# Attention output bias moved from PE matmuls to a VectorE add, with the evacuation of the output-projection tiles handed from ScalarE to VectorE

A Trainium2 kernel in raw Bass, reviewed for correctness before it was run.

## The reference

~~~python
import numpy as np
import jax
import jax.numpy as jnp
def _softmax(x, axis=-1):
    return jax.nn.softmax(x, axis=axis)
def _gelu(x):
    return jax.nn.gelu(x, approximate=True)
def _silu(x):
    return jax.nn.silu(x)
def _sigmoid(x):
    return jax.nn.sigmoid(x)
def _layernorm(x, axis=-1, eps=1e-05):
    m = jnp.mean(x, axis=axis, keepdims=True)
    v = jnp.var(x, axis=axis, keepdims=True)
    return (x - m) / jnp.sqrt(v + eps)
def _scatter_add(tgt, idx, src, axis=0):
    return tgt.at[idx].add(src)
def _segment_sum(src, seg, n):
    return jax.ops.segment_sum(src, seg, n)
kernel_name = 'mk_gps_d1_gnn_r16_cd2c35'
def setup_inputs(seed: int=0):
    np.random.seed(seed)
    _w = jnp.asarray
    def _rec_inputs():
        import jax
        import jax.numpy as jnp
        _gk = jax.random.key(seed)
        x = -0.0002117 + 1 * jax.random.normal(jax.random.fold_in(_gk, 1), (625, 1024), jnp.float32)
        src = jax.random.randint(jax.random.fold_in(_gk, 2), (20000,), 0, 625, jnp.int32)
        dst = jnp.minimum((625 * jax.random.uniform(jax.random.fold_in(_gk, 3), (20000,)) ** 2.0).astype(jnp.int32), 9999)
        _o = jnp.argsort(dst, stable=True)
        src = src[_o]
        dst = dst[_o]
        return (x, src, dst)
    x, src, dst = _rec_inputs()
    def _L0_gnn_setup():
        import jax, jax.numpy as jnp
        import numpy as np
        N_NODES = 25000
        N_EDGES = 25000
        D = 1024
        def _sage_layer(h, edge_src, edge_dst, deg_inv, W_self, W_neigh, b):
            msg = h[edge_src]
            agg = jax.ops.segment_sum(msg, edge_dst, num_segments=h.shape[0])
            mean = agg * deg_inv[:, None]
            return h @ W_self + mean @ W_neigh + b
        key = jax.random.key(seed)
        ks = jax.random.split(key, 8)
        s = 1.0 / np.sqrt(D)
        return {'x': jax.random.normal(ks[0], (N_NODES, D), dtype=jnp.float32), 'edge_src': jax.random.randint(ks[1], (N_EDGES,), 0, N_NODES, dtype=jnp.int32), 'edge_dst': jax.random.randint(ks[2], (N_EDGES,), 0, N_NODES, dtype=jnp.int32), 'W_self0': jax.random.normal(ks[3], (D, D), dtype=jnp.float32) * s, 'W_neigh0': jax.random.normal(ks[4], (D, D), dtype=jnp.float32) * s, 'b0': jnp.zeros((D,), dtype=jnp.float32), 'W_self1': jax.random.normal(ks[5], (D, D), dtype=jnp.float32) * s, 'W_neigh1': jax.random.normal(ks[6], (D, D), dtype=jnp.float32) * s, 'b1': jnp.zeros((D,), dtype=jnp.float32)}
    _L0_gnn_all = _L0_gnn_setup()
    _L0_gnn_in = {k: v for k, v in _L0_gnn_all.items() if k in ('W_self0', 'W_neigh0', 'b0', 'W_self1', 'W_neigh1', 'b1')}
    del _L0_gnn_all
    def _L0_mix_setup():
        import jax, jax.numpy as jnp
        import numpy as np
        B, T, DIM, H, DH = (4, 256, 1024, 16, 64)
        key = jax.random.key(seed)
        ks = jax.random.split(key, 6)
        s = lambda fan_in: 1.0 / np.sqrt(fan_in)
        x = jax.random.normal(ks[0], (B, T, DIM), dtype=jnp.float32)
        Wq = jax.random.uniform(ks[1], (DIM, H * DH), jnp.float32, -s(DIM), s(DIM))
        Wk = jax.random.uniform(ks[2], (DIM, H * DH), jnp.float32, -s(DIM), s(DIM))
        Wv = jax.random.uniform(ks[3], (DIM, H * DH), jnp.float32, -s(DIM), s(DIM))
        Wo = jax.random.uniform(ks[4], (H * DH, DIM), jnp.float32, -s(H * DH), s(H * DH))
        bo = jax.random.uniform(ks[5], (DIM,), jnp.float32, -s(H * DH), s(H * DH))
        return {'x': x, 'Wq': Wq, 'Wk': Wk, 'Wv': Wv, 'Wo': Wo, 'bo': bo}
    _L0_mix_all = _L0_mix_setup()
    _L0_mix_in = {k: v for k, v in _L0_mix_all.items() if k in ('Wq', 'Wk', 'Wv', 'Wo', 'bo')}
    del _L0_mix_all
    def _L0_ffn_setup():
        import jax, jax.numpy as jnp
        import numpy as np
        D = 1024
        F = 1024
        E = 8
        K = 2
        B, T = (2, 128)
        def _moe_forward(x, router_w, w1, w2, shared_gate_up, shared_down, shared_gate_w):
            b, t, d = x.shape
            xf = x.reshape(-1, d)
            n = xf.shape[0]
            logits = xf @ router_w
            probs = jax.nn.softmax(logits, axis=-1)
            topw, topi = jax.lax.top_k(probs, K)
            combine = jnp.zeros((n, E), dtype=probs.dtype).at[jnp.arange(n)[:, None], topi].add(topw)
            h = jax.nn.silu(jnp.einsum('nd,edf->nef', xf, w1))
            ye = jnp.einsum('nef,efd->ned', h, w2)
            routed = jnp.einsum('ne,ned->nd', combine, ye)
            gu = xf @ shared_gate_up
            gate, up = (gu[:, :F], gu[:, F:])
            shared = jax.nn.silu(gate) * up @ shared_down
            shared = jax.nn.sigmoid(xf @ shared_gate_w) * shared
            return (routed + shared).reshape(b, t, d)
        key = jax.random.key(seed)
        ks = jax.random.split(key, 7)
        std = 0.02
        x = jax.random.normal(ks[0], (B, T, D), dtype=jnp.float32)
        router_w = jax.random.normal(ks[1], (D, E), dtype=jnp.float32) * std
        w1 = jax.random.normal(ks[2], (E, D, F), dtype=jnp.float32) * std
        w2 = jax.random.normal(ks[3], (E, F, D), dtype=jnp.float32) * std
        shared_gate_up = jax.random.normal(ks[4], (D, 2 * F), dtype=jnp.float32) * std
        shared_down = jax.random.normal(ks[5], (F, D), dtype=jnp.float32) * std
        shared_gate_w = jax.random.normal(ks[6], (D, 1), dtype=jnp.float32) * std
        return {'x': x, 'router_w': router_w, 'w1': w1, 'w2': w2, 'shared_gate_up': shared_gate_up, 'shared_down': shared_down, 'shared_gate_w': shared_gate_w}
    _L0_ffn_all = _L0_ffn_setup()
    _L0_ffn_in = {k: v for k, v in _L0_ffn_all.items() if k in ('router_w', 'w1', 'w2', 'shared_gate_up', 'shared_down', 'shared_gate_w')}
    del _L0_ffn_all
    return {'x': x, 'src': src, 'dst': dst, 'L0_gnn_W_self0': _L0_gnn_in['W_self0'], 'L0_gnn_W_neigh0': _L0_gnn_in['W_neigh0'], 'L0_gnn_b0': _L0_gnn_in['b0'], 'L0_gnn_W_self1': _L0_gnn_in['W_self1'], 'L0_gnn_W_neigh1': _L0_gnn_in['W_neigh1'], 'L0_gnn_b1': _L0_gnn_in['b1'], 'L0_mix_Wq': _L0_mix_in['Wq'], 'L0_mix_Wk': _L0_mix_in['Wk'], 'L0_mix_Wv': _L0_mix_in['Wv'], 'L0_mix_Wo': _L0_mix_in['Wo'], 'L0_mix_bo': _L0_mix_in['bo'], 'L0_ffn_router_w': _L0_ffn_in['router_w'], 'L0_ffn_w1': _L0_ffn_in['w1'], 'L0_ffn_w2': _L0_ffn_in['w2'], 'L0_ffn_shared_gate_up': _L0_ffn_in['shared_gate_up'], 'L0_ffn_shared_down': _L0_ffn_in['shared_down'], 'L0_ffn_shared_gate_w': _L0_ffn_in['shared_gate_w']}
def reference(x, src, dst, L0_gnn_W_self0, L0_gnn_W_neigh0, L0_gnn_b0, L0_gnn_W_self1, L0_gnn_W_neigh1, L0_gnn_b1, L0_mix_Wq, L0_mix_Wk, L0_mix_Wv, L0_mix_Wo, L0_mix_bo, L0_ffn_router_w, L0_ffn_w1, L0_ffn_w2, L0_ffn_shared_gate_up, L0_ffn_shared_down, L0_ffn_shared_gate_w):
    import jax
    import jax.numpy as jnp
    def _L0_gnn_ref(x, edge_src, edge_dst, W_self0, W_neigh0, b0, W_self1, W_neigh1, b1):
        import jax, jax.numpy as jnp
        import numpy as np
        N_NODES = 25000
        N_EDGES = 25000
        D = 1024
        def _sage_layer(h, edge_src, edge_dst, deg_inv, W_self, W_neigh, b):
            msg = h[edge_src]
            agg = jax.ops.segment_sum(msg, edge_dst, num_segments=h.shape[0])
            mean = agg * deg_inv[:, None]
            return h @ W_self + mean @ W_neigh + b
        N = x.shape[0]
        deg = jax.ops.segment_sum(jnp.ones_like(edge_dst, dtype=x.dtype), edge_dst, num_segments=N)
        deg_inv = 1.0 / jnp.maximum(deg, 1.0)
        h = jax.nn.relu(_sage_layer(x, edge_src, edge_dst, deg_inv, W_self0, W_neigh0, b0))
        out = _sage_layer(h, edge_src, edge_dst, deg_inv, W_self1, W_neigh1, b1)
        return out
    def _L0_mix_ref(x, Wq, Wk, Wv, Wo, bo):
        import jax, jax.numpy as jnp
        import numpy as np
        B, T, DIM, H, DH = (4, 256, 1024, 16, 64)
        b, t, _ = x.shape
        to_heads = lambda y: y.reshape(b, t, H, DH).transpose(0, 2, 1, 3)
        q = to_heads(x @ Wq)
        k = to_heads(x @ Wk)
        v = to_heads(x @ Wv)
        q = jax.nn.softmax(q, axis=-1) * DH ** (-0.5)
        k = jax.nn.softmax(k, axis=-2)
        context = jnp.einsum('bhnd,bhne->bhde', k, v)
        attn = jnp.einsum('bhnd,bhde->bhne', q, context)
        attn = attn.transpose(0, 2, 1, 3).reshape(b, t, H * DH)
        return attn @ Wo + bo
    def _L0_ffn_ref(x, router_w, w1, w2, shared_gate_up, shared_down, shared_gate_w):
        import jax, jax.numpy as jnp
        import numpy as np
        D = 1024
        F = 1024
        E = 8
        K = 2
        B, T = (2, 128)
        def _moe_forward(x, router_w, w1, w2, shared_gate_up, shared_down, shared_gate_w):
            b, t, d = x.shape
            xf = x.reshape(-1, d)
            n = xf.shape[0]
            logits = xf @ router_w
            probs = jax.nn.softmax(logits, axis=-1)
            topw, topi = jax.lax.top_k(probs, K)
            combine = jnp.zeros((n, E), dtype=probs.dtype).at[jnp.arange(n)[:, None], topi].add(topw)
            h = jax.nn.silu(jnp.einsum('nd,edf->nef', xf, w1))
            ye = jnp.einsum('nef,efd->ned', h, w2)
            routed = jnp.einsum('ne,ned->nd', combine, ye)
            gu = xf @ shared_gate_up
            gate, up = (gu[:, :F], gu[:, F:])
            shared = jax.nn.silu(gate) * up @ shared_down
            shared = jax.nn.sigmoid(xf @ shared_gate_w) * shared
            return (routed + shared).reshape(b, t, d)
        return _moe_forward(x, router_w, w1, w2, shared_gate_up, shared_down, shared_gate_w)
    xn = _layernorm(x, axis=-1)
    x = x + _L0_gnn_ref(xn, src, dst, L0_gnn_W_self0, L0_gnn_W_neigh0, L0_gnn_b0, L0_gnn_W_self1, L0_gnn_W_neigh1, L0_gnn_b1) + _L0_mix_ref(xn[None], L0_mix_Wq, L0_mix_Wk, L0_mix_Wv, L0_mix_Wo, L0_mix_bo)[0]
    x = x + _L0_ffn_ref(_layernorm(x, axis=-1)[None], L0_ffn_router_w, L0_ffn_w1, L0_ffn_w2, L0_ffn_shared_gate_up, L0_ffn_shared_down, L0_ffn_shared_gate_w)[0]
    return x
_drawn_inputs = setup_inputs
def setup_inputs(seed=0):
    import zlib
    import numpy as np
    out = dict(_drawn_inputs(seed))
    spreads = {'L0_gnn_b0': (0.0, 0.1), 'L0_gnn_b1': (0.0, 0.1)}
    factors = {'L0_mix_Wq': 8.0,
     'L0_mix_Wk': 8.0,
     'L0_mix_Wv': 8.0,
     'L0_mix_Wo': 8.0,
     'L0_mix_bo': 3.876,
     'L0_ffn_shared_gate_w': 3.059}
    for name, (base, spread) in spreads.items():
        noise = np.random.default_rng([zlib.crc32(name.encode()), seed]).standard_normal(out[name].shape)
        drawn = base * np.exp(spread * noise) if base else spread * noise
        out[name] = jnp.asarray(drawn.astype(out[name].dtype))
    for name, factor in factors.items():
        out[name] = (out[name] * factor).astype(out[name].dtype)
    return out
~~~

## The kernel before

This version passed the check below.

Parts that the change does not touch are left out, as marked.

~~~python
import concourse.bass as bass
from concourse import mybir
from contextlib import ExitStack
def gps_layer(nc, x, src, dst, w_self0, w_neigh0, b0, w_self1, w_neigh1, b1,
              wq, wk, wv, wo, bo, router_w, w1, w2, gate_up, down, gate_w, out):
    f32, f32r, f16 = mybir.dt.float32, mybir.dt.float32r, mybir.dt.float16
    i32, u32 = mybir.dt.int32, mybir.dt.uint32
    ALU, ACT, AX = mybir.AluOpType, mybir.ActivationFunctionType, mybir.AxisListType
    N, D = x.shape
    E = src.shape[0]
    T = 125
    NT = N // T
    KF = D // 128
    HW = D // 2
    HK = KF // 2
    TP = 628
    TH = TP // 2
    LASTH = N - TH
    DH = 64
    HH = HW // DH
    X = router_w.shape[1]
    XP = X + 2
    B = 256
    BC = B // 128
    MAXB = X + (2 * N - X) // B + 1
    SLOTC = MAXB * BC
    CP = 125
    NC = E // CP
    NG = 5
    CG = NC // NG
    CB = 4
    GB = CG // CB
    OHB = 2
    GP = GB // OHB
    CD = (3, 2, 2, 2)
    DIGIT = 4096.0
    EPS = 1e-5
# ... lines 38 to 40 left out
    V, K, Q, O = halves(wv), halves(wk), halves(wq), halves(wo)
    N0, S0, N1, S1 = halves(w_neigh0), halves(w_self0), halves(w_neigh1), halves(w_self1)
    G, U, Dn = halves(gate), halves(up), halves(down)
    STREAM = [V[0], V[1], K[0], K[1], Q[0], Q[1], O[0], O[1], N0[0], S0[0], N0[1], S0[1],
# ... lines 45 to 48 left out
    RING = 4
    units = [("deg",)]
    KLAG = QLAG = 2
    Q_SPLITS = {0: (5, 0), 1: (5, 1), NT + 1: (6, 0), NT + 3: (6, 1)}
# ... lines 53 to 71 left out
    GEARLY = 2
# ... lines 73 to 80 left out
    XEP = [(s, f) for s in range(BC) for f in range(2)]
    block_units = ([("he", n) for n in range(KF // 2)] + [("xe+", s, f) for s, f in XEP[:-1]]
                   + [("y", 0, 0), ("xe+",) + XEP[-1]] + [("y", h, s) for h in range(2) for s in range(BC)][1:])
    BU = len(block_units) // RING
# ... lines 85 to 87 left out
    SIDE = 3
# ... lines 89 to 104 left out
    v_d = nc.dram_tensor("values", (N, D), f32, kind="Internal").ap()
    attn_d = nc.dram_tensor("attn_out", (N, D), f32, kind="Internal").ap()
    xn2_d = nc.dram_tensor("xn2_rows", (N, D), f32, kind="Internal").ap()
    slot_d = nc.dram_tensor("token_of_slot", (SLOTC * 128, 1), u32, kind="Internal").ap()
    y_d = nc.dram_tensor("expert_rows", (SLOTC * 128, D), f32, kind="Internal").ap()
# ... lines 110 to 114 left out
    with ctx:
        sem = lambda name: ctx.enter_context(nc.semaphore(name))
        BASE = (nc.sbuf_base + 31) // 32 * 32
        def at(name, offset, shape, dt):
            return nc.alloc_sbuf_tensor_at(name, shape, dt, offset=BASE + offset)
        HALF = KF * HW * 4
# ... lines 121 to 125 left out
        PAIR = 2 * KF * TP * 4
        RC = R2 + PAIR
        CS = (NT * TP * 4 + 31) // 32 * 32
        VS = (NT * TH * 4 + 31) // 32 * 32
        RCS = 2 * CS
        RG = RC + RCS
        RGS = NT * D * 4
        o_misc = RG + RGS
        w_hi = [at(f"w_hi{b}", o_w + 2 * b * HALF, [128, KF, HW], f32r) for b in range(2)]
        w_lo = [at(f"w_lo{b}", o_w + (2 * b + 1) * HALF, [128, KF, HW], f32r) for b in range(2)]
        w_raw = [at(f"w_raw{b}", o_raw + b * HALF // 2, [128, HK, HW], f32) for b in range(2)]
        xt_hi = at("xt_hi", R1, [128, KF, TP], f32r)
        xt_lo = at("xt_lo", R1 + PAIR // 2, [128, KF, TP], f32r)
        x1 = at("x1", R1, [T, NT, D], f32)
        part = at("part", R1 + R1S // 2, [T, NT, D], f32)
        gate_s = at("gate_s", R1 + R1S // 2, [128, HK, TP], f32)
        zrow = at("zrow", R1 + R1S // 2, [128, D], f32)
        xg = at("xg", R1 + R1S // 2 + HK * TP * 4, [128, BC, D], f32)
        TAIL = R2 + RGS
        k_tok = at("k_tok", R2, [T, NT, D], f32)
        at_lo = at("at_lo", R2, [128, KF, TP], f32r)
        k_exp = at("k_exp", TAIL, [128, 2, TP], f32)
        q_s = at("q_s", TAIL, [T, 2, HW], f32)
        o_s = at("o_s", TAIL, [T, 2, HW], f32)
        ctx_s = at("ctx_s", TAIL + 2 * TP * 4, [128, KF, 128], f32)
        q_t = [at("q_first", R2 + HK * TP * 4, [128, HK, TP], f32),
               at("q_second", TAIL + 2 * TP * 4 + KF * 512, [128, HK, TP], f32)]
        bias_o = at("bias_o", TAIL + 2 * TP * 4 + KF * 512, [1, 2, D], f32)
        t2_hi = at("t2_hi", R2, [128, KF, TP], f32r)
        t2_lo = at("t2_lo", R2 + PAIR // 2, [128, KF, TP], f32r)
        XE = KF * B * 4
        xe_hi = at("xe_hi", R2, [128, KF, B], f32r)
        xe_lo = at("xe_lo", R2 + XE, [128, KF, B], f32r)
        he_hi = at("he_hi", R2 + 2 * XE, [128, KF, B], f32r)
        he_lo = at("he_lo", R2 + 3 * XE, [128, KF, B], f32r)
        y_s = at("y_s", R2 + 4 * XE, [128, 2, HW], f32)
        c_hi = at("c_hi", RC, [T, NT, TP], f32r)
        c_lo = at("c_lo", RC + RCS // 2, [T, NT, TP], f32r)
        v_tok = at("v_tok", RG, [T, NT, D], f32)
        at_hi = at("at_hi", RG, [128, KF, TP], f32r)
        g_hi = at("g_hi", RG, [T, NT, HW], f32r)
        g_lo = at("g_lo", RG + RGS // 2, [T, NT, HW], f32r)
        y_g = [at("y_first", R1 + R1S // 2, [T, NT, D], f32), at("y_second", R2, [T, NT, D], f32)]
        assert R1S // 2 <= 4 * XE
        s_hi = at("s_hi", RC, [128, KF, TP], f32r)
        s_lo = at("s_lo", RC + PAIR // 2, [128, KF, TP], f32r)
        o_route = RC + PAIR
        x_s = at("x_s", RC, [T, NT, D], f32)
        c_f = at("c_f", R2, [T, NT, 2, TH], f32)
        cv = at("cv", R2 + CS, [T, NT, TH], f32)
        ch = at("ch", R2 + CS + VS, [T, NT, TH], i32)
        deg_s = at("deg_s", R2 + CS + 2 * VS, [T, 2, TH], f32)
# ... lines 178 to 241 left out
        ps = [ctx.enter_context(nc.psum_tensor(f"ps{n}", [128, 2, 512], f32)) for n in range(RING)]
        PS = lambda key: ps[slot(key)]
        side_banks = [ps[2][:, 1, :], ps[3][:, 0, :], ps[3][:, 1, :]]
        PB = lambda key: side_banks[slot(key) - RING] if slot(key) >= RING else ps[slot(key)][:, 0, :]
# ... lines 246 to 292 left out
            results += [("g1", h, i) for i in range(NT)]
        results += [("x2t", i, f) for i in range(NT) for f in range(2)]
        results += [("up", n) for n in range(KF)] + [("xe", s, f) for s in range(BC) for f in range(2)]
        nth = {key: n + 1 for n, key in enumerate(results)}
        R0 = len(results)
        block_results = [("he", n) for n in range(KF // 2)] + [("xe+", s, f) for s in range(BC) for f in range(2)]
        nth.update({key: R0 + n + 1 for n, key in enumerate(block_results)})
        BR = len(block_results)
        block = ctx.enter_context(nc.Block())
        @block.sync
        def _(sp):
            sp.dma_start(src_i[:, :], src.rearrange("(p c) -> p c", c=NC)).then_inc(idx_loaded, 16)
            sp.dma_start(dst_i[:, :], dst.rearrange("(p c) -> p c", c=NC)).then_inc(idx_loaded, 16)
            sp.dma_start(x_s[:, :, :], tok(x)).then_inc(x_loaded, 16)
            sp.dma_start(b0_s[:, :], b0.rearrange("(k p) -> p k", p=128),
                         allow_slow_non_contiguous=True).then_inc(b0_loaded, 16)
            def load(job, view):
                for s in range(2):
                    if job > 0:
                        sp.wait_ge(lo_done, 2 * (job - 1) + s + 1)
                    sp.dma_start(w_raw[s][:, :, :], view[:, s * HK:(s + 1) * HK, :]).then_inc(w_loaded[s], 16)
            for job in range(J_X):
                if job == J_O + 1:
                    sp.wait_ge(ready[slot(("at", KF - 1))], use(("at", KF - 1)) + 1)
                    sp.dma_start(bias_o[:, 0, :], bo.rearrange("(a n) -> a n", a=1)).then_inc(bias_loaded, 16)
                    sp.dma_start(bias_o[:, 1, :], b1.rearrange("(a n) -> a n", a=1)).then_inc(bias_loaded, 16)
                if job == J_L1 + 2:
                    sp.wait_ge(ready[slot(("h", KF - 1))], use(("h", KF - 1)) + 1)
                    sp.wait_ge(o_stored[0], 16 * NT)
                    sp.wait_ge(o_stored[1], 16 * NT)
                    sp.dma_start(x1[:, :, :], tok(x)).then_inc(x1_loaded, 16)
                    sp.dma_start(part[:, :, :], tok(attn_d)).then_inc(x1_loaded, 16)
                    sp.dma_start(rw_raw[:, :, 0:X], router_w.rearrange("(k p) e -> p k e", p=128)).then_inc(rw_loaded, 16)
                    sp.dma_start(rw_raw[:, :, X:X + 1], gate_w.rearrange("(k p) e -> p k e", p=128),
                                 allow_slow_non_contiguous=True).then_inc(rw_loaded, 16)
                if job == J_GU + 1:
                    sp.wait_ge(ln_done, 2 * NT)
                    sp.dma_start(tok(xn2_d), part[:, :, :]).then_inc(xn2_stored, 16)
                if job == J_Q:
                    sp.wait_ge(cnt_ready, NG)
                    for n in range(2):
                        sp.wait_ge(v_stored[n], 16 * NT)
                    sp.dma_start(v_tok[:, :, :], tok(v_d)).then_inc(v_loaded, 16)
                load(job, STREAM[job])
            sp.wait_ge(table_ready, 1)
            blocks = sp.value_load(table[0:1, 1, 0:1], min_val=1, max_val=MAXB - 1)
            with sp.Fori(0, blocks) as j:
                expert = sp.value_load(table[0:1, 0, bass.ds(j, 1)], min_val=0, max_val=X - 1)
                for i in range(4):
                    for s in range(2):
# ... lines 343 to 356 left out
        def _(pool):
# ... lines 358 to 383 left out
            nc.gpsimd.drain().then_inc(pads_set, 1)
            pool.wait_ge(ready[slot(("ctx", 1))], use(("ctx", 1)) + 1)
            nc.gpsimd.memset(q_t[0][:, :, N:TP], 0.0)
            nc.gpsimd.drain().then_inc(pads_set, 1)
            pool.wait_ge(ready[slot(("x1", 0, 0))], use(("x1", 0, 0)) + 1)
            nc.gpsimd.memset(as32(t2_hi[:, :, N:TP]), 0.0)
            nc.gpsimd.memset(as32(t2_lo[:, :, N:TP]), 0.0)
            nc.gpsimd.drain().then_inc(t2_padded, 1)
            pool.wait_ge(ready[slot(("x1", 1, NT - 1))], use(("x1", 1, NT - 1)) + 1)
            nc.gpsimd.iota(iota_m8[:, :], [[1, X]], base=-X, channel_multiplier=0, allow_small_or_imprecise_dtypes=True)
            nc.gpsimd.iota(iota_j[:, :], [[1, MAXB]], base=0, channel_multiplier=0, allow_small_or_imprecise_dtypes=True)
# ... lines 395 to 414 left out
            for s in range(BC):
                nc.gpsimd.indirect_dma_start(
                    out=xg[:, s, :], out_offset=None, in_=xn2_d,
                    in_offset=bass.IndirectOffsetOnAxis(ap=idx2[:, s:s + 1], axis=0)).then_inc(xg_loaded, 16)
            pool.wait_ge(ready[slot(("up", KF - 1))], use(("up", KF - 1)) + 1)
            pool.wait_ge(prod_done, KF)
            nc.gpsimd.memset(zrow[:, :], 0.0)
# ... lines 422 to 443 left out
        def _(act):
# ... lines 445 to 469 left out
            def hi_of(key, out_ap, in_ap, base=None):
                wait_unit(key, base)
                copy(out_ap, in_ap).then_inc(hi_out, 1)
            def normal_hi(i):
                for f in range(2):
                    hi_of(("xt", i, f), xt_hi[:, f * HK:(f + 1) * HK, i * T:(i + 1) * T],
                          PB(("xt", i, f))[:, 0:HK * T].rearrange("p (k t) -> p k t", t=T))
            def values(h, i):
# ... lines 478 to 480 left out
                if i:
                    act.wait_ge(v_stored[h], 16 * i)
                copy(v_s[:, h, :], PB(key)[0:T, :]).then_inc(v_copied, 1)
                act.wait_ge(v_copied, n + 1)
                nc.scalar.drain().then_inc(free[slot(key)], 1)
                act.dma_start(v_d[i * T:(i + 1) * T, h * HW:(h + 1) * HW], v_s[:, h, :]).then_inc(v_stored[h], 16)
            for g in range(NG):
                destinations(g, 0)
# ... lines 489 to 520 left out
            for n in range(NT):
                copy(c_hi[:, n, :], c_f[:, n, :, :].rearrange("p a b -> p (a b)")).then_inc(ch_done, 1)
            def keys_back(m):
                key = ("kt", m)
                wait_unit(key)
                copy(k_tok[:, 0:4, m * 128:(m + 1) * 128],
                     PS(key)[0:T, 0, :].rearrange("p (i n) -> p i n", i=4)).then_inc(kt_done, 1)
                copy(k_tok[:, 4, m * 128:(m + 1) * 128], PS(key)[0:T, 1, 0:128]).then_inc(kt_done, 1)
                act.wait_ge(kt_done, 2 * (m + 1))
                nc.scalar.drain().then_inc(free[slot(key)], 1)
            act.wait_ge(cl_done, NT)
            for m in range(KF + KLAG):
                if m < KF:
                    wait_unit(("k", m))
                    act.wait_ge(k_max, m + 1)
                    if m >= 2:
                        act.wait_ge(ready[slot(("kt", m - 2))], use(("kt", m - 2)) + 1)
                    nc.scalar.activation(k_exp[:, m % 2, 0:TH], PS(("k", m))[:, 0, 0:TH], ACT.Exp,
                                         bias=k_nm[:, m % 2:m % 2 + 1], accum_out=k_sum[:, m, 0:1])
                    nc.scalar.activation(k_exp[:, m % 2, TH:N], PS(("k", m))[:, 1, 0:LASTH], ACT.Exp,
                                         bias=k_nm[:, m % 2:m % 2 + 1], accum_out=k_sum[:, m, 1:2])
                    nc.scalar.drain().then_inc(k_expd, 1)
                    nc.scalar.drain().then_inc(free[slot(("k", m))], 1)
                if m >= KLAG:
                    keys_back(m - KLAG)
# ... lines 546 to 549 left out
            for m in range(2 * NT + QLAG):
                if m < 2 * NT:
                    act.wait_ge(q_sub, m + 1)
                    nc.scalar.activation(q_s[:, m % 2, :], q_s[:, m % 2, :], ACT.Exp).then_inc(q_expd, 1)
                if m >= QLAG:
                    n = m - QLAG
                    if n == 0:
                        act.wait_ge(pads_set, 2)
                    wait_unit(("qt", n))
                    copy(q_t[n // NT][:, :, n % NT * T:(n % NT + 1) * T],
                         PS(("qt", n))[:, 0, 0:HK * T].rearrange("p (k t) -> p k t", t=T)).then_inc(qt_done, 1)
                    act.wait_ge(qt_done, n + 1)
                    nc.scalar.drain().then_inc(free[slot(("qt", n))], 1)
                if m in Q_SPLITS:
                    split_hi(Q_SPLITS[m][0], quarters=Q_SPLITS[m][1:])
                if m == 2 * NT - 1:
                    for n in range(HK):
                        attention_hi(n)
            for n in range(HK, KF):
                attention_hi(n)
            for h in range(2):
                split_hi(J_O + h + 1)
                for i in range(NT):
                    n = h * NT + i
                    wait_unit(("o", h, i))
                    if n >= 2:
                        act.wait_ge(o_stored[n % 2], 16 * (n // 2))
                    copy(o_s[:, n % 2, :], PS(("o", h, i))[0:T, 0, :]).then_inc(free[slot(("o", h, i))], 1)
                    act.wait_ge(free[slot(("o", h, i))], use(("o", h, i)) + 1)
                    act.dma_start(attn_d[i * T:(i + 1) * T, h * HW:(h + 1) * HW],
                                  o_s[:, n % 2, :]).then_inc(o_stored[n % 2], 16)
            for h in range(2):
                split_hi(J_L0 + 2 * h + 1)
                for i in range(NT):
                    hi_of(("g0", h, i), g_hi[:, i, :], PS(("g0", h, i))[0:T, 0, :])
                split_hi(J_L0 + 2 * h + 2)
                for n in range(HK):
                    if h == 0 and n == 0:
                        act.wait_ge(o_stored[0], 16 * NT)
                        act.wait_ge(o_stored[1], 16 * NT)
                    act.wait_ge(h_relu, h * HK + n + 1)
                    hi_of(("h", h * HK + n), halved(t2_hi, h * HK + n), moving(("h", h * HK + n)))
            for h in range(2):
                split_hi(J_L1 + 2 * h + 1)
                for i in range(NT):
                    hi_of(("g1", h, i), g_hi[:, i, :], PS(("g1", h, i))[0:T, 0, :])
                split_hi(J_L1 + 2 * h + 2)
            act.wait_ge(rw_loaded, 32)
            copy(rw_hi[:, :, :], rw_raw[:, :, :]).then_inc(rwh_done, 1)
            def normal_hi_2(i):
                wait_unit(("x2t", i))
                for f in range(2):
                    copy(t2_hi[:, f * HK:(f + 1) * HK, i * T:(i + 1) * T],
# ... lines 603 to 612 left out
            wait_unit(("lg",))
            copy(lgT[:, :].rearrange("p (c n) -> p c n", c=2), PS(("lg",))[0:XP, :, 0:TH]).then_inc(lgT_done, 1)
            act.wait_ge(lgT_done, 1)
            nc.scalar.drain().then_inc(free[slot(("lg",))], 1)
            def gate(n):
                key = ("gt", n)
# ... lines 619 to 625 left out
                act.wait_ge(gate_done, n + 1)
                nc.scalar.drain().then_inc(free[slot(key)], 1)
            gate(0)
            act.wait_ge(lg_sub, 1)
# ... lines 630 to 647 left out
            for s in range(BC):
                act.dma_start(y_c[:, (MAXB - 1) * BC + s, 0:HW], zrow[:, 0:HW]).then_inc(y_stored[s], 16)
                act.dma_start(y_c[:, (MAXB - 1) * BC + s, HW:D], zrow[:, HW:D]).then_inc(y_rows, 16)
            with act.Fori(blocks, MAXB - 1) as j:
                for s in range(BC):
                    act.dma_start(y_block(j * BC + s, 0, D), zrow[:, :]).then_inc(y_rows, 16)
            with act.Fori(0, blocks) as j:
                for h in range(2):
                    split_hi(J_X + h + 1, j)
                    for n in range(h * HK // 2, (h + 1) * HK // 2):
# ... lines 658 to 660 left out
                        act.wait_ge(silu_done, j * (KF // 2) + (n + 1))
                        copy(he_hi[:, 2 * n:2 * n + 2, :].rearrange("p k n -> p (k n)"), PS(key)[:, 0, :]).then_inc(hi_out, 1)
                def rows_hi(s, f):
                    hi_of(("xe+", s, f), xe_hi[:, f * HK:(f + 1) * HK, s * 128:(s + 1) * 128],
# ... lines 665 to 667 left out
                for h in range(2):
                    split_hi(J_X + 2 + h + 1, j)
                    for s in range(BC):
                        key = ("y", h, s)
                        wait_unit(key, j)
                        act.wait_ge(y_stored[s], j * 32 + (16 * h + 16))
                        copy(y_s[:, s, :], PS(key)[:, 0, :]).then_inc(y_copied, 1)
                        act.wait_ge(y_copied, j * (2 * BC) + (h * BC + s + 1))
                        act.sem_inc(free[slot(key)], 1)
                        act.dma_start(y_block(j * BC + s, h * HW, (h + 1) * HW), y_s[:, s, :]).then_inc(y_stored[s], 16)
                        if h == s == 0:
                            rows_hi(*XEP[-1])
                act.sem_inc(y_rows, 16 * BC)
        @block.vector
        def _(dve):
            V_ = nc.vector
            def split_lo(job, base=None, quarters=(0, 1)):
                b = job % 2
                for s in quarters:
                    done = 2 * job + s + 1
                    dve.wait_ge(hi_done, done if base is None else base * 8 + done)
                    k = slice(s * HK, (s + 1) * HK)
                    V_.tensor_tensor(w_lo[b][:, k, :], w_raw[s][:, :, :], as32(w_hi[b][:, k, :]),
                                     ALU.subtract).then_inc(lo_done, 1)
            def lo_of(key, out_ap, in_ap, hi_ap, base=None):
                dve.wait_ge(hi_out, nth[key] if base is None else base * BR + nth[key])
                V_.tensor_tensor(out_ap, in_ap, as32(hi_ap), ALU.subtract).then_inc(lo_out, 1)
                dve.wait_ge(lo_out, nth[key] if base is None else base * BR + nth[key])
# ... lines 696 to 741 left out
            def unpack():
# ... lines 743 to 748 left out
                V_.drain().then_inc(cv_free, 1)
            dve.wait_ge(iotas_set, 1)
            def transposed_lo(key, lo, hi, i, f, w=T, base=None):
                at_ = (slice(None), slice(f * HK, (f + 1) * HK), slice(i * w, (i + 1) * w))
                lo_of(key, lo[at_], PB(key)[:, 0:HK * w].rearrange("p (k t) -> p k t", t=w), hi[at_], base)
            for g in range(NG):
# ... lines 755 to 759 left out
                if g:
                    dve.wait_ge(cv_ready, g)
                    unpack()
                else:
                    dve.wait_ge(consts_set, 1)
                    dve.wait_ge(x_loaded, 16)
                    moments(x_s[:, g, :])
                one_hots(g, 2)
# ... lines 768 to 775 left out
            for f in range(2):
                transposed_lo(("xt", NT - 1, f), xt_lo, xt_hi, NT - 1, f)
            dve.wait_ge(cv_ready, NG)
            unpack()
            V_.drain().then_inc(c_ready, 1)
            split_lo(J_K)
            wait_unit(("deg",))
            V_.tensor_scalar(deg_s[:, :, :], PS(("deg",))[0:T, :, 0:TH], 1.0, None, ALU.max)
            V_.drain().then_inc(free[slot(("deg",))], 1)
            V_.reciprocal(deg_s[:, :, :], deg_s[:, :, :])
            V_.drain()
# ... lines 787 to 789 left out
            for n in range(NT):
                dve.wait_ge(ch_done, n + 1)
                V_.tensor_tensor(c_lo[:, n, :], c_f[:, n, :, :].rearrange("p a b -> p (a b)"), as32(c_hi[:, n, :]),
                                 ALU.subtract).then_inc(cl_done, 1)
            for m in range(KF):
# ... lines 795 to 799 left out
                if m >= 2:
                    dve.wait_ge(k_expd, m - 1)
                V_.tensor_scalar(k_nm[:, b:b + 1], k_m2[:, b, 0:1], k_m2[:, b, 1:2], -1.0,
                                 ALU.max, ALU.mult).then_inc(k_max, 1)
                if m % HK == 0:
                    split_lo(J_K + m // HK + 1)
            dve.wait_ge(k_expd, KF)
            dve.wait_ge(pads_set, 1)
            V_.tensor_tensor(k_rs[:, :], k_sum[:, :, 0], k_sum[:, :, 1], ALU.add)
            V_.drain()
            V_.reciprocal(k_rs[:, :], k_rs[:, :])
            V_.drain()
            for c in range(2):
                wait_unit(("ctx", c))
                for p in range(HK):
                    m = c * HK + p
                    for a in range(0, 128, DH):
                        V_.tensor_scalar(ctx_s[a:a + DH, m, a:a + DH],
                                         PS(("ctx", c))[a:a + DH, 0, p * 128 + a:p * 128 + a + DH],
                                         k_rs[a:a + DH, m:m + 1], None, ALU.mult)
                V_.drain().then_inc(free[slot(("ctx", c))], 1)
                V_.drain().then_inc(ctx_done, 1)
            def attention_lo(n):
# ... lines 823 to 825 left out
            for m in range(2 * NT + QLAG):
                if m < 2 * NT:
                    key, b = ("q", m), m % 2
                    wait_unit(key)
                    V_.reduce_max(q_m[:, :], heads(PS(key)[0:T, 0, :]), axis=AX.X)
                    V_.drain()
                    if m >= 2:
                        dve.wait_ge(ready[slot(("qt", m - 2))], use(("qt", m - 2)) + 1)
                    V_.tensor_tensor(heads(q_s[:, b, :]), heads(PS(key)[0:T, 0, :]), wide(q_m[:, :]),
                                     ALU.subtract).then_inc(q_sub, 1)
                    V_.drain().then_inc(free[slot(key)], 1)
                    dve.wait_ge(q_expd, m + 1)
                    V_.reduce_sum(q_sum[:, :], heads(q_s[:, b, :]), axis=AX.X)
                    V_.drain()
                    V_.reciprocal(q_sum[:, :], q_sum[:, :])
                    V_.drain()
                    V_.scalar_tensor_tensor(heads(q_s[:, b, :]), heads(q_s[:, b, :]), float(DH) ** -0.5,
                                            wide(q_sum[:, :]), ALU.mult, ALU.mult).then_inc(q_done, 1)
                    if m in Q_SPLITS:
                        split_lo(Q_SPLITS[m][0], quarters=Q_SPLITS[m][1:])
                if m == 2 * NT - 1:
                    for n in range(HK):
                        attention_lo(n)
            for n in range(HK, KF):
                attention_lo(n)
            for h in range(2):
                split_lo(J_O + h + 1)
            dve.wait_ge(b0_loaded, 16)
            for h in range(2):
                split_lo(J_L0 + 2 * h + 1)
                for i in range(NT):
                    key = ("g0", h, i)
                    lo_of(key, g_lo[:, i, :], PS(key)[0:T, 0, :], g_hi[:, i, :])
                split_lo(J_L0 + 2 * h + 2)
                for n in range(h * HK, (h + 1) * HK):
                    key = ("h", n)
                    wait_unit(key)
                    V_.tensor_scalar(moving(key), moving(key), b0_s[:, n:n + 1], 0.0, ALU.add,
                                     ALU.max).then_inc(h_relu, 1)
                    lo_of(key, halved(t2_lo, n), moving(key), halved(t2_hi, n))
            def normal_lo_2(i):
                for f in range(2):
                    at_ = (slice(None), slice(f * HK, (f + 1) * HK), tile(i))
                    dve.wait_ge(hi_out, nth[("x2t", i, f)])
                    V_.tensor_tensor(t2_lo[at_], PS(("x2t", i))[:, f, 0:HK * T].rearrange("p (k t) -> p k t", t=T),
                                     as32(t2_hi[at_]), ALU.subtract).then_inc(lo_out, 1)
                V_.drain().then_inc(free[slot(("x2t", i))], 1)
            for h in range(2):
                split_lo(J_L1 + 2 * h + 1)
                for i in range(NT):
                    key = ("g1", h, i)
                    lo_of(key, g_lo[:, i, :], PS(key)[0:T, 0, :], g_hi[:, i, :])
                split_lo(J_L1 + 2 * h + 2)
                dve.wait_ge(x1_loaded, 32)
                cols_h = slice(h * HW, (h + 1) * HW)
                for i in range(NT):
                    key = ("x1", h, i)
                    wait_unit(key)
                    V_.tensor_tensor(x1[:, i, cols_h], x1[:, i, cols_h], PS(key)[0:T, 0, :], ALU.add)
                    V_.drain().then_inc(free[slot(key)], 1)
                    V_.tensor_tensor(x1[:, i, cols_h], x1[:, i, cols_h], part[:, i, cols_h], ALU.add)
                    if h == 1:
                        if i == 0:
                            dve.wait_ge(rwh_done, 1)
                            V_.tensor_tensor(rw_lo[:, :, :], rw_raw[:, :, :], as32(rw_hi[:, :, :]),
                                             ALU.subtract).then_inc(rwl_done, 1)
# ... lines 892 to 898 left out
            ti = lambda ap: ap.unsqueeze(1).to_broadcast([T, NT, X])
            dve.wait_ge(route_set, 1)
            wait_unit(("lt",))
            V_.tensor_copy(lg[:, :, :], PS(("lt",))[0:T, 0, 0:NT * XP].rearrange("p (i e) -> p i e", e=XP))
            V_.drain().then_inc(free[slot(("lt",))], 1)
            V_.reduce_max(r1[:, :], lg[:, :, 0:X], axis=AX.X)
            V_.drain()
            V_.tensor_tensor(pr[:, :, :], lg[:, :, 0:X], ex(r1[:, :]), ALU.subtract).then_inc(lg_sub, 1)
            dve.wait_ge(lg_expd, 2)
            V_.reduce_sum(r1[:, :], pr[:, :, :], axis=AX.X)
            V_.tensor_scalar(wts[:, 2, :], wts[:, 2, :], 1.0, None, ALU.add)
# ... lines 910 to 915 left out
            for c, mask in enumerate((m1, m2)):
# ... lines 917 to 926 left out
                if c == 0:
                    V_.scalar_tensor_tensor(pr[:, :, :], m1[:, :, :], -2.0, pr[:, :, :], ALU.mult, ALU.add)
                    V_.drain()
            V_.tensor_tensor(mm[:, :, :], m1[:, :, :], m2[:, :, :], ALU.add).then_inc(m_ready, 1)
            def shared_lo(h):
                for n in range(h * HK, (h + 1) * HK):
                    key = ("up", n)
                    wait_unit(key)
                    dve.wait_ge(gate_done, n + 1)
                    V_.tensor_tensor(moving(key), moving(key), gate_s[:, n % HK, :].rearrange("p (c n) -> p c n", c=2),
                                     ALU.mult).then_inc(prod_done, 1)
# ... lines 938 to 957 left out
            V_.tensor_tensor(pr[:, :, :], pos, ti(start[:, :]), ALU.add)
            V_.drain().then_inc(free[slot(("pos",))], 1)
            for c, mask in enumerate((m1, m2)):
                V_.tensor_tensor(eq[:, :, :], pr[:, :, :], mask[:, :, :], ALU.mult)
# ... lines 962 to 1016 left out
        def _(pe):
# ... lines 1018 to 1055 left out
            def values(h, i):
                key = ("v", h, i)
                weights(J_V + h)
                pe.wait_ge(lo_out, nth[("xt", i, 1)])
                claim(key)
                by_tokens(key, PB(key)[0:T, :], XT, J_V + h, tile(i)).then_inc(ready[slot(key)], 1)
            def count(g, lo, hi):
                with pe.Fori(lo, hi) as c:
# ... lines 1064 to 1097 left out
            for n in range(SIDE):
                pe.wait_ge(free[RING + n], len(side[n::SIDE]))
            def context(c):
                pe.wait_ge(kt_done, 2 * (c + 1) * HK)
# ... lines 1102 to 1131 left out
            def attend(n):
                key = ("at", n)
                pe.wait_ge(ctx_done, 2)
                pe.wait_ge(qt_done, NT if n < HK else 2 * NT)
                claim(key)
                for c in range(2):
                    last = mat(PS(key)[:, c, 0:TH], ctx_s[:, n, :], q_t[n // HK][:, n % HK, c * TH:(c + 1) * TH], start=True, stop=True)
                last.then_inc(ready[slot(key)], 1)
            for m in range(2 * NT + QLAG):
                if m < 2 * NT:
                    if m % NT == 0:
                        weights(J_Q + m // NT)
                    key = ("q", m)
                    claim(key)
                    by_tokens(key, PS(key)[0:T, 0, :], XT, J_Q + m // NT, tile(m % NT)).then_inc(ready[slot(key)], 1)
                if m >= QLAG:
                    n = m - QLAG
                    pe.wait_ge(q_done, n + 1)
                    transposes(("qt", n), lambda a: q_s[:, n % 2, a * 128:(a + 1) * 128], HK, T, T)
                if m == 2 * NT - 1:
                    for n in range(HK):
                        attend(n)
            for n in range(HK, KF):
                attend(n)
            for h in range(2):
                weights(J_O + h)
                for i in range(NT):
                    key = ("o", h, i)
                    claim(key)
                    by_tokens(key, PS(key)[0:T, 0, :], AT, J_O + h, tile(i), stop=False,
                              arrives=(lambda k: nth[("at", k)]) if h == i == 0 else None)
                    if h == i == 0:
                        pe.wait_ge(bias_loaded, 32)
                    for a in range(2):
                        last = mat(PS(key)[0:T, 0, :], ones[0:1, 0:T], bias_o[:, a, h * HW:(h + 1) * HW],
                                   start=False, stop=a == 1)
                    last.then_inc(ready[slot(key)], 1)
            pe.wait_ge(cl_done, NT)
            for h in range(2):
                job = J_L0 + 2 * h
                weights(job)
                for i in range(NT):
                    key = ("g0", h, i)
                    claim(key)
                    by_tokens(key, PS(key)[0:T, 0, :], XT, job, tile(i)).then_inc(ready[slot(key)], 1)
                weights(job + 1)
                for n in range(h * HK, (h + 1) * HK):
                    key = ("h", n)
                    claim(key)
                    by_features(key, n, XT, job + 1, stop=False)
                    pe.wait_ge(lo_out, nth[("g0", h, NT - 1)])
                    g_cols = slice(n % HK * 128, (n % HK + 1) * 128)
                    for c in range(2):
                        for i in range(NT):
                            last = passes(PS(key)[:, c, 0:TH], (g_hi[:, i, g_cols], g_lo[:, i, g_cols]),
                                          [t[:, i, c * TH:(c + 1) * TH] for t in (c_hi, c_lo)], False, i == NT - 1)
                    last.then_inc(ready[slot(key)], 1)
            def normal_across(i):
                key = ("x2t", i)
                pe.wait_ge(ln_done, NT + i + 1)
                claim(key)
# ... lines 1193 to 1196 left out
            for h in range(2):
                job = J_L1 + 2 * h
                weights(job)
                for i in range(NT):
                    key = ("g1", h, i)
                    claim(key)
                    by_tokens(key, PS(key)[0:T, 0, :], T2, job, tile(i),
                              arrives=(lambda k: nth[("h", k)]) if h == i == 0 else None).then_inc(ready[slot(key)], 1)
                weights(job + 1)
                for i in range(NT):
                    key = ("x1", h, i)
                    claim(key)
                    by_tokens(key, PS(key)[0:T, 0, :], T2, job + 1, tile(i), stop=False)
                    pe.wait_ge(lo_out, nth[("g1", h, NT - 1)])
                    for s in range(NT):
                        last = passes(PS(key)[0:T, 0, :], [t[:, s, tile(i)] for t in (c_hi, c_lo)],
# ... lines 1213 to 1224 left out
            def logits(c):
# ... lines 1226 to 1228 left out
                return last
            pe.wait_ge(lo_out, nth[("x2t", NT - 3, 1)])
            gates(0, 0)
            pe.wait_ge(rwl_done, 1)
# ... lines 1233 to 1236 left out
            pe.wait_ge(t2_padded, 1)
            pe.wait_ge(lo_out, nth[("x2t", NT - 1, 1)])
            logits(1).then_inc(ready[slot(("lg",))], 1)
            gates(0, 1)
# ... lines 1241 to 1268 left out
            for s in range(BC):
                for f in range(2):
                    transposes(("xe", s, f), lambda a: xg[:, s, (f * HK + a) * 128:(f * HK + a + 1) * 128], HK, 128, 128)
            pe.wait_ge(lo_out, nth[("up", KF - 1)])
            def shared_out(h, job, base=None):
                weights(job, base)
                for i in range(NT):
                    key = ("sd", h, i)
                    claim(key, base)
                    by_tokens(key, PS(key)[0:T, 0, :], SH, job, tile(i)).then_inc(ready[slot(key)], 1)
            shared_out(0, J_D)
            pe.wait_ge(table_ready, 1)
# ... lines 1281 to 1311 left out
_INS = ['x', 'src', 'dst', 'L0_gnn_W_self0', 'L0_gnn_W_neigh0', 'L0_gnn_b0', 'L0_gnn_W_self1', 'L0_gnn_W_neigh1',
        'L0_gnn_b1', 'L0_mix_Wq', 'L0_mix_Wk', 'L0_mix_Wv', 'L0_mix_Wo', 'L0_mix_bo', 'L0_ffn_router_w', 'L0_ffn_w1',
        'L0_ffn_w2', 'L0_ffn_shared_gate_up', 'L0_ffn_shared_down', 'L0_ffn_shared_gate_w']
def kernel(**inputs):
# ... lines 1316 to 1321 left out
    for name in _INS:
        a = _np.ascontiguousarray(inputs[name])
        arrays[f"in_{name}"] = a
        args.append(nc.dram_tensor(f"in_{name}", a.shape, _mybir.dt.from_np(a.dtype), kind="ExternalInput").ap())
    shape = arrays["in_x"].shape
    args.append(nc.dram_tensor("out_0", shape, _mybir.dt.float32, kind="ExternalOutput").ap())
# ... lines 1328 to 1331 left out
~~~

## The change

The two biases that join the attention output, `bo` and `b1`, are loaded broadcast over the 125 token partitions and summed once on VectorE. Each output-projection tile then leaves PSUM through one VectorE add that puts projection plus bias into `o_s`. This removes two rank-one bias matmuls per tile from TensorE and the copy from ScalarE. ScalarE now only waits for the finished tile and issues the store to `attn_d`.

~~~diff
--- before.py
+++ after.py
@@ -149,9 +149,9 @@
         o_s = at("o_s", TAIL, [T, 2, HW], f32)
         ctx_s = at("ctx_s", TAIL + 2 * TP * 4, [128, KF, 128], f32)
         q_t = [at("q_first", R2 + HK * TP * 4, [128, HK, TP], f32),
                at("q_second", TAIL + 2 * TP * 4 + KF * 512, [128, HK, TP], f32)]
-        bias_o = at("bias_o", TAIL + 2 * TP * 4 + KF * 512, [1, 2, D], f32)
+        bias_o = at("bias_o", TAIL + 2 * TP * 4 + KF * 512, [T, 2, D], f32)
         t2_hi = at("t2_hi", R2, [128, KF, TP], f32r)
         t2_lo = at("t2_lo", R2 + PAIR // 2, [128, KF, TP], f32r)
         XE = KF * B * 4
         xe_hi = at("xe_hi", R2, [128, KF, B], f32r)
@@ -313,10 +313,10 @@
                     sp.dma_start(w_raw[s][:, :, :], view[:, s * HK:(s + 1) * HK, :]).then_inc(w_loaded[s], 16)
             for job in range(J_X):
                 if job == J_O + 1:
                     sp.wait_ge(ready[slot(("at", KF - 1))], use(("at", KF - 1)) + 1)
-                    sp.dma_start(bias_o[:, 0, :], bo.rearrange("(a n) -> a n", a=1)).then_inc(bias_loaded, 16)
-                    sp.dma_start(bias_o[:, 1, :], b1.rearrange("(a n) -> a n", a=1)).then_inc(bias_loaded, 16)
+                    sp.dma_start(bias_o[:, 0, :], bo.partition_broadcast(T)).then_inc(bias_loaded, 16)
+                    sp.dma_start(bias_o[:, 1, :], b1.partition_broadcast(T)).then_inc(bias_loaded, 16)
                 if job == J_L1 + 2:
                     sp.wait_ge(ready[slot(("h", KF - 1))], use(("h", KF - 1)) + 1)
                     sp.wait_ge(o_stored[0], 16 * NT)
                     sp.wait_ge(o_stored[1], 16 * NT)
@@ -570,13 +570,9 @@
             for h in range(2):
                 split_hi(J_O + h + 1)
                 for i in range(NT):
                     n = h * NT + i
-                    wait_unit(("o", h, i))
-                    if n >= 2:
-                        act.wait_ge(o_stored[n % 2], 16 * (n // 2))
-                    copy(o_s[:, n % 2, :], PS(("o", h, i))[0:T, 0, :]).then_inc(free[slot(("o", h, i))], 1)
-                    act.wait_ge(free[slot(("o", h, i))], use(("o", h, i)) + 1)
+                    act.wait_ge(o_copied, n + 1)
                     act.dma_start(attn_d[i * T:(i + 1) * T, h * HW:(h + 1) * HW],
                                   o_s[:, n % 2, :]).then_inc(o_stored[n % 2], 16)
             for h in range(2):
                 split_hi(J_L0 + 2 * h + 1)
@@ -847,10 +843,21 @@
                     for n in range(HK):
                         attention_lo(n)
             for n in range(HK, KF):
                 attention_lo(n)
+            dve.wait_ge(bias_loaded, 32)
+            V_.tensor_tensor(bias_o[:, 0, :], bias_o[:, 0, :], bias_o[:, 1, :], ALU.add)
+            V_.drain()
             for h in range(2):
                 split_lo(J_O + h + 1)
+                for i in range(NT):
+                    key, n = ("o", h, i), h * NT + i
+                    wait_unit(key)
+                    if n >= 2:
+                        dve.wait_ge(o_stored[n % 2], 16 * (n // 2))
+                    V_.tensor_tensor(o_s[:, n % 2, :], PS(key)[0:T, 0, :], bias_o[:, 0, h * HW:(h + 1) * HW],
+                                     ALU.add).then_inc(o_copied, 1)
+                    V_.drain().then_inc(free[slot(key)], 1)
             dve.wait_ge(b0_loaded, 16)
             for h in range(2):
                 split_lo(J_L0 + 2 * h + 1)
                 for i in range(NT):
@@ -1157,16 +1164,10 @@
                 weights(J_O + h)
                 for i in range(NT):
                     key = ("o", h, i)
                     claim(key)
-                    by_tokens(key, PS(key)[0:T, 0, :], AT, J_O + h, tile(i), stop=False,
-                              arrives=(lambda k: nth[("at", k)]) if h == i == 0 else None)
-                    if h == i == 0:
-                        pe.wait_ge(bias_loaded, 32)
-                    for a in range(2):
-                        last = mat(PS(key)[0:T, 0, :], ones[0:1, 0:T], bias_o[:, a, h * HW:(h + 1) * HW],
-                                   start=False, stop=a == 1)
-                    last.then_inc(ready[slot(key)], 1)
+                    by_tokens(key, PS(key)[0:T, 0, :], AT, J_O + h, tile(i),
+                              arrives=(lambda k: nth[("at", k)]) if h == i == 0 else None).then_inc(ready[slot(key)], 1)
             pe.wait_ge(cl_done, NT)
             for h in range(2):
                 job = J_L0 + 2 * h
                 weights(job)
~~~

## The check

The check is the build for the chip, then a run in the instruction-level simulator with its race detector on. The run must end, and the outputs must be finite and agree with the reference within bounds. The ways it can end:

A. it passes
B. a data race: two accesses to the same memory (SBUF, PSUM or DRAM) that nothing orders, a PSUM bank conflict among them
C. a semaphore race: a wait that different increments can meet, or an increment or clear that is not ordered with a wait and can change what the wait sees
D. deadlock or hang: instructions wait on each other for ever, whether the build finds the cycle, the simulator stops, or the run times out
E. NaN or inf turns up in an output or on the way
F. wrong values: finite, but they differ from the reference by more than the check allows
G. a read of memory that was never written or still holds another tile's data, or an access out of bounds
H. the build refuses the kernel: no space, an operand or instruction that the hardware rules do not allow, or a check of the builder such as low-precision accumulation
I. the chip stops the program with an error

## The review, before the run

**Space for the wider `bias_o`.** It still takes 2·1024·4 = 8192 bytes per partition, now on 125 partitions instead of one. With `TAIL = R2 + 20480` it spans R2+29600 to R2+37792. `o_s` (R2+20480 to 24576) and `ctx_s` (R2+25504 to 29600) end before it, and the region ends at R2+40192. Among the layouts shown, its live overlaps are `q_second` before and `t2_lo` after.

**`bias_o` load against `q_second`.** The last readers are the `attend` matmuls with n ≥ HK. SP waits `ready[slot(("at", KF - 1))]` before the DMAs. The ScalarE copies and the Pool pad writes are ordered before those matmuls through `qt_done` and `pads_set`. The old load had the same guard, and it covers all partitions.

**`bias_o` load against its reader.** Two DMAs add 16 each, and `dve.wait_ge(bias_loaded, 32)` needs both. The in-place sum is elementwise on identical access patterns, and `V_.drain()` follows before the sum is read. PE no longer touches `bias_o`, so dropping its wait is right.

**`bias_o` and `o_s` against `t2_lo`.** VectorE itself writes `t2_lo`, long after its last drained read of `bias_o`. `t2_lo` chunks 0 and 1 cover `o_s`. ScalarE waits both `o_stored` semaphores at `16 * NT` before the first `hi_of(("h", 0))`, and `lo_of` waits for that `hi_out`.

**`o_s` double buffer.** It shares bytes with `q_s`, whose last readers are the `qt` transposes. PE issues those before the first `o` tile, so `wait_unit(key)` covers them. Tile n ≥ 2 waits `o_stored[n % 2] >= 16 * (n // 2)`: n=2 needs 16, n=8 needs 64. Each parity gets five stores, 80 in total, which matches `16 * NT`. The store for n waits `o_copied >= n + 1`, attached to the VectorE write. At most one store per parity is in flight.

**PSUM ring.** `free` for an `o` unit is still raised once, now by the VectorE drain after its read. PE claims the slot only after that. ScalarE no longer reads these banks. Without the bias matmuls, `by_tokens` closes its own group, as the `q` and `g0` calls do. `.then_inc(ready...)` on its result, with `arrives`, matches `g1`.

**Deadlock.**
- Taking the stream order as jobs 6 and 7 for O, job 6 is already split in the Q loop.
- VectorE waits for the bias, which needs only the last `attend`. It then waits for `split_hi(7)`, which ScalarE issues before any `o_copied` wait.
- VectorE drains all five h=0 tiles before `split_lo(8)`. ScalarE reaches `split_hi(8)` after `o_copied` reaches 5.
- SP's load of job 8 needs `lo_done` for job 7, already given.
- PE's fifth tile needs the slot of an earlier tile, which VectorE frees without needing job 8.
- After ten tiles `split_hi(9)` follows, needing PE's job 7 and SP's load of job 9, which needs `lo_done` for job 8, already given. No cycle.

**Operands and numerics.** The add has one PSUM input and one SBUF input, all fp32, all starting at partition 0, 512 columns wide. The Trainium skill's VectorE page warns about two SBUF inputs in different quadrants; the bias sum starts both at partition 0. The fp32 sum `attn@Wo + (bo + b1)` is the same quantity as before, and `part` still receives it once.

**DMA shape.** `bo.partition_broadcast(T)` gives [125, 1024], matching `bias_o[:, 0, :]`. Only the source repeats, which the skill's DMA page permits.

**Least trusted place.** `o_copied` appears in the new code, but no declaration appears in the change. It must already be declared among the omitted lines and have no other user. If it were missing, the build would stop on the name. If another phase counted on it, the waits would shift. The naming beside `v_copied`, `y_copied` and `o_stored`, and a change that touches no declaration, suggest a leftover semaphore. `partition_broadcast` carries a smaller risk of the same kind.

Chances: A 0.86, B 0.03, C 0.01, D 0.02, E 0.01, F 0.01, G 0.01, H 0.05, I 0.00.

Forecast: A

## The result

The version passed the check.

## Which parts matter

Each of these was run through the same check:

- the change without its part at lines 317 to 318 (from `sp.dma_start(bias_o[:, 0, :], bo.rearrange("(a n) -> a n", a=1)).then_`) of the kernel before: was refused by the build ("AssertionError: in_.size() = 1024, out.size() = 128000 in_.shape = (1, 1024), out.shape = (125, 1024) /   line 1329, in kernel: gps_layer(nc, *args) /   line 302, in gps_layer: @block.sync")
- the change without its part at lines 851 to 853 (from `for h in range(2):`) of the kernel before: deadlocked ("DeadlockException: Deadlock detected! / simulate(): machine quiescent with 44 timeline(s) still parked — deadlock: /   core 0 I-1151: parked on SemWait { wait: SyncWait { sync_type: semaphore, id: 154, ant_name: Some("o_copied"), wait_mode: sem_ge_imm, wait_value: Some(1), wait_reg: None }, receive_overhead_ns: 4 }")
- the change without its part at lines 1161 to 1168 (from `by_tokens(key, PS(key)[0:T, 0, :], AT, J_O + h, tile(i), stop=False,`) of the kernel before: was refused by the build ("AssertionError: matmul contraction dimension (K) mismatch: lhsT has 1, rhs has 125 /   line 1335, in kernel: gps_layer(nc, *args) /   line 1023, in gps_layer: @block.tensor")

## Why

The change holds because its four parts move together: load shape, consumer, store trigger and matmul group.

**Shape coupling.** `bias_o` becomes `[T, 2, D]`, so its load must produce 125 rows. With the old load kept, the build refused it: "in_.shape = (1, 1024), out.shape = (125, 1024)". With the old PE block kept, the build refused "lhsT has 1, rhs has 125", because `ones[0:1, 0:T]` has one partition and `bias_o[:, a, ...]` now has 125. Neither partial edit reaches a run.

**`o_copied`.** The only printed wait is `act.wait_ge(o_copied, n + 1)`, and the only printed increment is on the VectorE add. With the part at lines 851 to 853 left out, the run deadlocked with a timeline parked on `o_copied` at wait value 1. That value is n = 0, the trip h = 0, i = 0. The semaphore is therefore declared, and nothing else had raised it by then.

**Order of splits and tiles.** ScalarE's code runs `split_hi(J_O + 1)`, five `o_copied` waits, then `split_hi(J_O + 2)`. VectorE's runs `split_lo(J_O + 1)`, five adds, then `split_lo(J_O + 2)`. Each add raises what ScalarE needs before VectorE reaches its next `dve.wait_ge(hi_done, ...)`. Had both `split_lo` calls stayed in front of the tile loop, VectorE would wait for a `hi_done` that ScalarE raises only after five `o_copied` counts, and VectorE's own adds, further down, would raise those (not run).

**The bias bytes.** `bias_o` covers R2+29600 to R2+37792, inside `q_second`, which starts at the same offset. SP's `sp.wait_ge(ready[slot(("at", KF - 1))], ...)` puts both loads after the `attend` matmuls that read `q_second`. `dve.wait_ge(bias_loaded, 32)` takes both increments of 16, and `V_.drain()` separates the in-place sum from its readers. Waiting for only 16 could let the sum start before both loads land (not run).

The same bytes later hold part of `t2_lo`. VectorE writes those feature rows itself, behind the drain that follows every tile's add.

**`o_s`.** Tile n ≥ 2 waits `o_stored[n % 2]` at `16 * (n // 2)`: 16 for n = 2 and 3, up to 64 for n = 8 and 9. Those are exactly the earlier stores of that parity. This wait moved from ScalarE to VectorE with the write. Had it been dropped, the add could overwrite a row block still being stored (not run). The bytes belonged to `q_s` before; PE issues the `qt` transposes ahead of the first `o` tile, so `wait_unit(key)` covers them.

**PSUM.** Each `o` unit is still freed once, by `V_.drain().then_inc(free[slot(key)], 1)` after the read, and ScalarE no longer reads the `o` units. Without the two bias matmuls, `stop=False` goes, and `ready` rises on the result of `by_tokens`, as at `q` and `g0`.

**Numbers.** `bo + b1` enters `attn_d` once and `part` brings it into `x1` once, as before.

The runs decide the shape coupling, and that ScalarE's wait on `o_copied` is not met without the VectorE part. No run shows which individual wait or drain inside the new VectorE block is needed; those rest on reading and on the clean pass.

## On a chip

No chip run or timing is shown, so whether moving the work to VectorE saves time is open. By the Trainium skill's page "DMA: Bandwidth & Descriptors", an SP-issued DMA with 125 as the slowest dimension of both its access patterns is split over 5 engines, since 5 is the largest divisor of 125 up to 16; this concerns the speed of the two bias loads and not their result.

## The review in hindsight

The forecast was right. The deciding step was the deadlock walk, above all "VectorE drains all five h=0 tiles before `split_lo(8)`. ScalarE reaches `split_hi(8)` after `o_copied` reaches 5." That checks the interleaving of the two engines' programs, where a `split_lo` moved ahead of the adds would close a cycle (not run).

The `o_stored` counts (16 at n = 2, 64 at n = 8, 80 in all per parity) and the byte ranges of `bias_o` were worked out in numbers and agree with the code.

The place named as least trusted was `o_copied`, whose declaration is not in the change. The run without the VectorE part names that semaphore in its deadlock message and shows it still below 1, so it exists and nothing had raised it beforehand. The only build risk the review named was a missing name, and the pass shows that `o_copied` and `partition_broadcast` were both accepted. The two partial versions that the build refused failed on shape, which is a different cause.

## What to carry to other kernels

When an evacuation moves from one engine to another, move the whole set together, here the wait for the finished tile, the buffer-reuse wait, the slot release and the increment that triggers the store. A waiter left without its increment deadlocks, as the run without the VectorE loop shows.

Then lay the two engines' programs side by side and check that the new work comes before any wait on something the other engine does only after receiving it.

When an operand changes from a row on one partition to a broadcast over many, check every producer and consumer of that tile against the new shape; two partial versions were refused at build for this.
